# A change to a kernel

A Trainium2 kernel in raw Bass. Each change is traced through the code before it is run; then its result is given, and at the end why.

## The inputs

From the reference program:

~~~python
kernel_name = 'mk_flamingo_gated_d4_seqx_r8_7a48c4'
~~~

The reference program's inputs, by name, type and shape:

~~~text
x: float32 [8, 128, 128]
ctx_1024: float32 [8, 77, 128]
mask_Bx1xS2_ik0: int32 [8, 1, 77]
mask_Bx1xSxS2_ik1: int32 [8, 1, 128, 77]
g_xattn: float32 [4]
g_ffn: float32 [4]
L0_xattn_Wu: float32 [128, 32]
L0_xattn_Wv: float32 [128, 32]
L0_ffn_gate_w: float32 [8, 128]
L0_ffn_wg: float32 [8, 128, 176]
L0_ffn_wu: float32 [8, 128, 176]
L0_ffn_wd: float32 [8, 176, 128]
L0_ffn_swg: float32 [128, 352]
L0_ffn_swu: float32 [128, 352]
L0_ffn_swd: float32 [352, 128]
L1_xattn_Wq: float32 [128, 128]
L1_xattn_bq: float32 [128]
L1_ffn_ln_g: float32 [128]
L1_ffn_ln_b: float32 [128]
L1_ffn_router_w: float32 [128, 8]
L1_ffn_up_W: float32 [8, 128, 512]
L1_ffn_up_b: float32 [8, 512]
L1_ffn_down_W: float32 [8, 512, 128]
L1_ffn_down_b: float32 [8, 128]
L1_ffn_spec0_W: float32 [2, 512, 512]
L1_ffn_spec0_b: float32 [2, 512]
L1_ffn_ln0_g: float32 [2, 512]
L1_ffn_ln0_b: float32 [2, 512]
L1_ffn_spec1a_W: float32 [2, 512, 256]
L1_ffn_spec1a_b: float32 [2, 256]
L1_ffn_spec1b_W: float32 [2, 256, 512]
L1_ffn_spec1b_b: float32 [2, 512]
L1_ffn_ln1_g: float32 [2, 512]
L1_ffn_ln1_b: float32 [2, 512]
L1_ffn_spec2_W: float32 [2, 512, 512]
L1_ffn_spec2_b: float32 [2, 512]
L2_xattn_W: float32 [128, 256]
L2_xattn_b: float32 [128]
L2_ffn_w_gate: float32 [352, 128]
L2_ffn_w_up: float32 [352, 128]
L2_ffn_w_down: float32 [128, 352]
L3_xattn_Wq: float32 [8, 8]
L3_xattn_Wk: float32 [8, 8]
L3_xattn_Wv: float32 [8, 8]
L3_xattn_Wo: float32 [128, 128]
L3_xattn_bo: float32 [128]
L3_ffn_router_w: float32 [128, 8]
L3_ffn_router_b: float32 [8]
L3_ffn_w1: float32 [8, 128, 512]
L3_ffn_b1: float32 [8, 512]
L3_ffn_w2: float32 [8, 512, 128]
L3_ffn_b2: float32 [8, 128]
~~~

## The kernel

This version passes the check below. Parts that the changes do not touch are left out, as marked.

~~~python
import numpy as np
import concourse.bass as bass
from concourse import mybir
from contextlib import ExitStack
B, S, D = 8, 128, 128
T = B * S
KC = 77
NH, DK = 16, 8
R0 = 32
E = 8
HALF = 512
TH = HALF // S
I0 = 176
F1, F2 = 512, 256
F3 = 512
# ... lines 16 to 21 stand in the diff
U0COLS = 4 * I0 + 3 * D
RING = (0, 1, 2, 3, 6, 7)
HELD = ("x_last", "x_gate", "y_copy", "y_back", "y_sum", "y_stats", "y_scale", "x_turn", "x_copy", "q_up", "q_copy",
        "late_scale", "late_stats", "late_norm")
JOBS = ("up", "spec0", "spec1a", "spec1b", "spec2", "turn", "wgt", "spread")
def weave(*lists):
    out = []
# ... lines 29 to 33 left out
def plan():
    areas = []
    at = dict(raw=0)
    def area(unit, kind, base, cols, rows=128):
        raw = at["raw"] if at["raw"] + cols <= RAWCOLS else 0
        at["raw"] = raw + cols
# ... lines 40 to 77 left out
    def dealt(items, more, per):
        out = []
        for s in items:
            out.append(s)
            out += more[:per]
            more = more[per:]
        return out, more
    order = {0: [], 1: [], 3: []}
    before = {0: strips(0), 1: strips(E0P), 3: strips(E0P + E) + strips(E0P + E + 1)}
# ... lines 87 to 122 left out
    def with_weighing(order):
        out, seen, due = [], set(), []
        for s in order:
            out.append(s)
            if s["kind"] == "spread" or s["kind"] == "down" and s["i"] == 3:
# ... lines 128 to 130 left out
                seen.add(key)
# ... lines 132 to 140 left out
    wq = [dict(kind="quantise", layer=1, i=i, k=k) for i in range(7) for k in range(9)]
# ... lines 142 to 206 left out
    for layer in (0, 1, 3):
        for s in before[layer] + order[layer]:
# ... lines 209 to 240 left out
            elif k == "weigh":
                n["weigh"] += 1
                n["add"] += s["e"] > 0
# ... lines 244 to 246 left out
            s.update({c: n[c] for c in ("act", "dve", "hid", "down", "norm", "add")})
# ... lines 248 to 253 left out
def program(nc, a, out):
# ... lines 255 to 292 left out
    with ctx:
        def sb(name, shape, dt=fp32):
            return ctx.enter_context(nc.sbuf_tensor(name, shape, dt))
        def sem(name):
            return ctx.enter_context(nc.semaphore(name))
        X = sb("X", [128, B, D])
        XN = sb("XN", [128, B, D])
        XT = sb("XT", [128, T])
        XTh = sb("XTh", [128, T], fp32r)
        XTl = sb("XTl", [128, T], fp32r)
# ... lines 303 to 320 left out
        XM = nc.alloc_sbuf_tensor_at("XM", [128, B, D], fp32, offset=turned_at + 4 * 2 * NH * KC)
        WGS = nc.alloc_sbuf_tensor_at("WGS", [128, B, 3 * 32], bf16, offset=ctx_at + 4 * 10 * B * E)
        WGT = sb("WGT", [3 * 32, T], bf16)
# ... lines 324 to 327 left out
        ATT = over("ATT", 0, [128, 8 * HALF])
        ATT3 = over("ATT3", 1, [128, 8 * HALF])
        ATT2 = over("ATT2", 2, [128, 8 * HALF])
        QT = [ATT[:, 3 * HALF:4 * HALF], ATT[:, 7 * HALF:8 * HALF]]
        SUB = ATT[:, 0:NH * KC]
        PB = ATT[:, 4 * HALF:4 * HALF + NH * KC]
        PT = ATT2[0:KC, 0:NH * S]
        ON = ATT2[:, 2048:3072]
        ONT = ATT3[:, 1024:2048]
        K3T = ATT3[:, 2048:2048 + B * KC]
        OT = ATT3[:, 3072:4096]
# ... lines 339 to 346 stand in the diff
        HQ = ATT[:, 3072:3072 + 2 * I2]
        HQT = ATT3[:, 0:2 * 3 * S]
        ident = sb("ident", [128, 128])
        identb = sb("identb", [128, 128], bf16)
        ones = sb("ones", [1, 128])
        onesr = sb("onesr", [33, 128], fp32r)
        HM = sb("HM", [128, NH])
# ... lines 354 to 374 left out
        W2S = [sb("W2S0", [128, I2]), sb("W2S1", [128, I2])]
        W2Q = over("W2Q", 3, [128, 2 * I2 + 3 * D])
# ... lines 377 to 392 left out
        RSTD = sb("RSTD", [128, B])
        NM = sb("NM", [128, B])
        NMR = sb("NMR", [128, B])
        MHALF = sb("MHALF", [128, B])
        MX = sb("MX", [128, NH])
        RC = sb("RC", [128, NH])
        RT = nc.alloc_sbuf_tensor_at("RT", [128, 10, B * E], fp32, offset=ctx_at)
        WB = XN[:, :, :].rearrange("p b d -> p (b d)")
        YW = nc.alloc_sbuf_tensor_at("YW", [128, T], fp32, offset=ctx_at)
# ... lines 402 to 407 stand in the diff
        in_w2 = sem("in_w2")
        mask1_in, mask3_in = sem("mask1_in"), sem("mask3_in")
        loaded = [sem(f"loaded{r['n']}") for r in AREAS]
        pool_const, pool_step = sem("pool_const"), sem("pool_step")
        dve_step = sem("dve_step")
        const_copied = sem("const_copied")
        var_ready, rstd_ready, xn_ready = sem("var_ready"), sem("rstd_ready"), sem("xn_ready")
# ... lines 415 to 428 left out
        ont_full, ont_ready, wo_full = sem("ont_full"), sem("ont_ready"), sem("wo_full")
        max_done = sem("max_done")
        cs_ready, cr_full, cr_ready, a2_full = sem("cs_ready"), sem("cr_full"), sem("cr_ready"), sem("a2_full")
        logit_full, dif_ready, gate_exp = sem("logit_full"), sem("dif_ready"), sem("gate_exp")
        wg_ready, wgs_ready = sem("wg_ready"), sem("wgs_ready")
        hi_done, lo_done = sem("hi_done"), sem("lo_done")
# ... lines 435 to 440 stand in the diff
        wq_ready, wq_full, wq_copied, xq_ready = sem("wq_ready"), sem("wq_full"), sem("wq_copied"), sem("xq_ready")
        f2_up, f2_silu, f2_q, f2_t, f2_tc, f2_down = (sem("f2_up"), sem("f2_silu"), sem("f2_q"), sem("f2_t"),
                                                      sem("f2_tc"), sem("f2_down"))
        f2_used, f2_added = sem("f2_used"), sem("f2_added")
        row_ready, rowr_zero, row_high = sem("row_ready"), sem("rowr_zero"), sem("row_high")
        stored = sem("stored")
# ... lines 447 to 494 left out
        for m, name in enumerate(("L2_ffn_w_gate", "L2_ffn_w_up")):
            for c in range(3):
                k = min(128, I2 - 128 * c)
                LAYER2.append((W2R[0:k, m, c, :], a[name][128 * c:128 * c + k, :]))
        LAYER2.append((W2R[:, 2, :, :].rearrange("p c k -> p (c k)")[:, 0:I2], a["L2_ffn_w_down"]))
# ... lines 500 to 502 left out
        def _(sp):
# ... lines 504 to 507 left out
            for r in AREAS:
                if r["after_strip"]:
                    sp.wait_ge(lo_done, r["after_strip"])
                for c, n, src in area_loads(r):
                    dst = RAW[0:r["rows"], r["raw"] + c:r["raw"] + c + n]
                    if len(src.shape) == 3:
                        dst = dst.rearrange("p (c n) -> p c n", c=src.shape[1])
                    sp.dma_start(dst, src).then_inc(loaded[r["n"]], 16)
                if r["unit"] == 1 and r["kind"] == "down_rest":
                    for dst, src in SMALL:
                        sp.dma_start(dst, src).then_inc(in_small, 16)
                if r["unit"] == E0P and r["kind"] == "up":
                    for dst, src in LAYER2:
                        sp.dma_start(dst, src).then_inc(in_w2, 16)
                    sp.wait_ge(y0_full, 2)
                    for dst, src in ROWS:
                        sp.dma_start(dst, src).then_inc(in_rows, 16)
# ... lines 525 to 534 left out
        def _(pool):
# ... lines 536 to 556 left out
            def rstd(*steps):
                for k in steps:
# ... lines 559 to 563 left out
                    step(g.tensor_tensor(RSTD[:, c], VE[:, c], MHALF[:, c], ALU.pow))
                    g.tensor_tensor(NMR[:, c], NM[:, c], RSTD[:, c], ALU.mult).then_inc(rstd_ready, 1)
            def low_part(s):
# ... lines 567 to 569 left out
                g.tensor_tensor(lo, RAW[0:r["rows"], r["raw"] + s["c0"]:r["raw"] + s["c1"]], hi.bitcast(fp32),
                                ALU.subtract).then_inc(lo_done, 1)
            def mixture(layer):
                for s in ORDER[layer]:
                    if s["kind"] == "split":
                        low_part(s)
                    elif s["kind"] in ("spec0", "spec1b"):
                        i = TH * s["h"] + s["i"]
                        pool.wait_ge(tvar_ready, s["norm"])
                        g.tensor_tensor(RSTD[:, i:i + 1], VE[:, i:i + 1], MHALF[:, 0:1], ALU.pow).then_inc(trstd_ready, 1)
                    elif s["kind"] == "weigh" and 0 < s["e"] < E - 1:
# ... lines 581 to 583 left out
                        if s["add"] > 1:
                            pool.wait_ge(y_added, s["add"] - 1)
                        g.tensor_tensor(y, y, YW[:, (d % 2) * HALF:(d % 2 + 1) * HALF], ALU.add).then_inc(y_added, 1)
# ... lines 587 to 589 left out
            def head_keys(layer, kt, some):
                if layer == 1 and 0 in some:
                    pool.wait_ge(heads_ready, 1)
                for b in some:
                    keys = kt[:, b * KC:(b + 1) * KC].rearrange("p (o k) -> p o k", o=1)
                    heads = HG4[:, :].rearrange("p (h o) -> p h o", o=1)
                    g.tensor_tensor(BDK[:, b, :].rearrange("p (h k) -> p h k", h=GH),
                                    keys.to_broadcast([128, GH, KC]), heads.to_broadcast([128, GH, KC]),
                                    ALU.mult).then_inc(bdk_ready, 1)
# ... lines 599 to 617 left out
            for k in range(4):
# ... lines 619 to 623 left out
                g.tensor_tensor(ROWr[32:33, c], ROW[32:33, c], ROWr[32:33, c].bitcast(fp32),
                                ALU.subtract).then_inc(row_ready, 1)
# ... lines 626 to 644 left out
        def _(act):
            s = nc.scalar
            for dst, src in FIRST:
                act.dma_start(dst, src).then_inc(in_first, 16)
            def copy(o, i):
                return s.activation(o, i, ACT.Copy)
            def high_part(s_):
# ... lines 652 to 657 left out
                copy(hi, RAW[0:r["rows"], r["raw"] + s_["c0"]:r["raw"] + s_["c1"]]).then_inc(hi_done, 1)
# ... lines 659 to 674 left out
            def y0_out(h):
                act.wait_ge(y0_full, h + 1)
                copy(XT[:, h * HALF:(h + 1) * HALF], PS[4 + h][:, :]).then_inc(y0_copied, 1)
# ... lines 678 to 681 left out
            def mixture(n, layer):
                for s_ in ORDER[layer]:
# ... lines 684 to 711 left out
                    if kind == "wgt":
                        act.wait_ge(ring_full, j + 1)
                        copy(WGT[:, h * HALF:(h + 1) * HALF], bank[0:96, :]).then_inc(act_freed, 1)
                    elif kind == "spread":
# ... lines 716 to 719 left out
                        copy(WB[:, (d % 2) * HALF:(d % 2 + 1) * HALF], bank[:, :]).then_inc(act_freed, 1)
                    elif kind == "gate_up":
# ... lines 722 to 725 left out
                        s.activation(G[:, k % 4, 0:2 * I0], bank[:, 0:2 * I0], ACT.Silu).then_inc(act_freed, 1)
                    elif kind == "turn0":
                        act.wait_ge(ring_full, j + 1)
                        rows = 128 if i < 2 else 2 * I0 - 256
                        copy(HID[s_["buf"]][0][0:rows, i * HALF:(i + 1) * HALF], bank[0:rows, :]).then_inc(act_high, 1)
                    else:
                        act.wait_ge(ring_full, j + 1)
                        scale = 1.0
# ... lines 734 to 741 left out
                        else:
                            at = 8 * (e % 4) + 4 * (e // 4) + i
                            func = ACT.Gelu if e % 4 == 0 else ACT.Identity
                            scale, bias = LG1[:, at:at + 1], LB1[:, at:at + 1]
                        if s_["hi"] == "act":
                            s.activation(HID[s_["buf"]][0][:, i * HALF:(i + 1) * HALF], bank[:, :], func,
                                         bias=bias, scale=scale)
                        s.activation(bank[:, :], bank[:, :], func, bias=bias, scale=scale).then_inc(act_freed, 1)
            def attention(first, scale):
                g0 = first * NG
                for i in range(B * NG + BACK_LAG - 1):
                    b = first + (i - VALUE_LAG - NG) // NG
                    if b >= first and (i - VALUE_LAG) % NG == 0:
                        act.wait_ge(o_full, b + 1)
                        c = slice((b % 2) * HALF, (b % 2 + 1) * HALF)
                        copy(OT[:, c], PS[6 + b % 2][:, :]).then_inc(ot_ready, 1)
                    g = g0 + i - EVAC_LAG
                    if g0 <= g < g0 + B * NG and g % NG != NG - 1:
                        act.wait_ge(pt_full, g + 1)
                        copy(PT[:, (g % 4) * HALF:(g % 4 + 1) * HALF], PS[3 + g % 2][0:KC, :]).then_inc(pt_act, 1)
                    g = g0 + i
                    if i < B * NG:
# ... lines 764 to 766 left out
                        s.activation(group(PB, g), group(SUB, g), ACT.Exp, scale=scale).then_inc(exp_done, 1)
# ... lines 768 to 787 left out
            def bias_row(k):
# ... lines 789 to 791 left out
                copy(ROWr[0:1, c], ROW[0:1, c])
                copy(ROWr[32:33, c], ROW[32:33, c]).then_inc(row_high, 1)
            def heads_turned(h, bank):
                act.wait_ge(ont_full, h + 1)
                copy(ONT[:, h * HALF:(h + 1) * HALF], bank[:, :]).then_inc(ont_ready, 1)
            for i in range(2):
                act.wait_ge(ctxt_full, i + 1)
                copy(CT[:, i * 4 * KC:(i + 1) * 4 * KC], PS[4 + i][:, 0:4 * KC]).then_inc(ct_ready, 1)
# ... lines 800 to 804 left out
            for i in range(2):
                act.wait_ge(a0_up, i + 1)
                copy(VP0[:, i * 4 * KC:(i + 1) * 4 * KC], PS[2 + i][0:R0, 0:4 * KC]).then_inc(a0_upc, 1)
# ... lines 808 to 810 left out
            for i in range(2):
                act.wait_ge(a0_up, i + 3)
                copy(U0T[:, i * HALF:(i + 1) * HALF], PS[i][0:R0, :]).then_inc(a0_upc, 1)
            for i in range(2):
                act.wait_ge(a0_sub, i + 1)
                c = slice(i * 4 * KC, (i + 1) * 4 * KC)
                s.activation(PB[:, c], SUB[:, c], ACT.Exp, scale=float(R0) ** -0.5).then_inc(a0_exp, 1)
            for i in range(2):
                act.wait_ge(a0_pt, i + 1)
                copy(PT[:, i * HALF:(i + 1) * HALF], PS[6 + i][0:KC, :]).then_inc(a0_ptc, 1)
# ... lines 821 to 831 left out
            copy(CR, PS[1][0:B, 0:D]).then_inc(cr_ready, 1)
            for i in range(2):
                act.wait_ge(k3_full, i + 1)
                copy(K3T[:, i * 4 * KC:(i + 1) * 4 * KC], PS[2 + i][:, 0:4 * KC]).then_inc(k3_ready, 1)
# ... lines 836 to 839 left out
            for i in range(2):
                act.wait_ge(v3_full, i + 1)
                last = copy(V1[:, 4 * i:4 * i + 4, :].rearrange("k b (h d) -> k (b h) d", h=NH)[:, :, 0:DK],
                            PS[4 + i][0:KC, :].rearrange("k (n d) -> k n d", d=DK))
                last.then_inc(v3_ready, 1)
            scaled(6, 1, X, XN)
            act.wait_ge(wq_full, 1)
            copy(W2Q[:, 0:I2], PS[2][:, 0:I2])
            copy(W2Q[:, I2:2 * I2], PS[3][:, 0:I2])
            for c in range(3):
# ... lines 850 to 855 stand in the diff
                    m = t % 2
                    act.wait_ge(f2_up, t + 1)
# ... lines 858 to 873 stand in the diff
            for i in range(2):
                act.wait_ge(q_full, i + 3)
                copy(QT[i], PS[i][:, :]).then_inc(q_ready, 1)
            attention(B, float(D) ** -0.5)
            heads_turned(1, PS[0])
            for h in range(2):
                scaled(8, h, X, XN)
# ... lines 881 to 883 left out
        def _(dve):
# ... lines 885 to 891 left out
            def now(ins):
                step(ins)
                settle()
            def tg(i):
                return TG[:, i:i + 1]
            def moments(h, src):
                for t in range(TH * h, TH * h + TH):
                    step(v.bn_stats(ST[:, t, :], src[:, t, :]))
            def variances(n, h):
# ... lines 901 to 905 left out
                step(v.tensor_scalar(NM[:, c], MV[:, c, 0], -1.0, None, ALU.mult))
                v.tensor_scalar(VE[:, c], MV[:, c, 1], EPS, None, ALU.add).then_inc(var_ready, 1)
                settle()
            def stats(n, h, src):
                moments(h, src)
                variances(n, h)
            def norm(n, src, arrive=None):
                for h in range(2):
                    if arrive:
                        arrive(h)
                    stats(n, h, src)
            def low_of_xt(n, halves=range(2)):
                for h in halves:
                    dve.wait_ge(xth_ready, 2 * n + h + 1)
                    c = slice(h * HALF, (h + 1) * HALF)
                    v.tensor_tensor(XTl[:, c], XT[:, c], XTh[:, c].bitcast(fp32), ALU.subtract).then_inc(xtl_ready, 1)
            def per_token(m, row):
                return m[:, row, :].rearrange("p (t o) -> p t o", o=1).to_broadcast([128, B, E])
            def route(n, layer, k):
# ... lines 925 to 930 left out
                if k == 0:
# ... lines 932 to 934 left out
                    if layer == 3:
                        now(v.tensor_tensor(rt3(9), lg.rearrange("p (t e) -> p t e", e=E),
                                            RB3[:, :].rearrange("p (o e) -> p o e", o=1).to_broadcast([128, B, E]), ALU.add))
# ... lines 938 to 940 left out
                    v.tensor_tensor(rt3(0), rt3(9), per_token(RM, 0), ALU.subtract).then_inc(dif_ready, 1)
                elif k == 1:
                    dve.wait_ge(gate_exp, n + 1)
                    if layer < 3:
                        now(v.tensor_reduce(RM[:, 1, :], rt3(1), AX.X, ALU.add))
                elif k == 2:
                    now(v.reciprocal(RM[:, 2, :], RM[:, 1, :]))
                elif k == 3:
                    now(v.tensor_tensor(rt3(2), rt3(1), per_token(RM, 2), ALU.mult))
                elif k < 16:
# ... lines 951 to 956 left out
                    elif m == 2:
                        now(v.tensor_tensor(rt(4), rt(3), rev, ALU.mult))
# ... lines 959 to 962 left out
                    elif m == 5:
                        now(v.scalar_tensor_tensor(rt(7), rt(5), -1.0e30, rt(scores), ALU.mult, ALU.add))
                elif k == 16:
                    now(v.tensor_tensor(rt(8), rt(5), rt(6), ALU.add))
                elif k == 17:
                    now(v.tensor_tensor(rt(8), rt(8), rt(prob), ALU.mult))
                elif k == 18:
                    now(v.tensor_reduce(RM[:, 0, :], rt3(8), AX.X, ALU.add))
                elif k == 19:
                    if layer == 0:
                        now(v.tensor_scalar(RM[:, 0, :], RM[:, 0, :], 1e-20, None, ALU.add))
                    now(v.reciprocal(RM[:, 1, :], RM[:, 0, :]))
                elif k == 20:
                    now(v.tensor_tensor(rt3(8), rt3(8), per_token(RM, 1), ALU.mult))
                elif k == 21:
                    v.tensor_scalar(WG[:, :], rt(8), tg(4 + layer), None, ALU.mult).then_inc(wg_ready, 1)
# ... lines 979 to 982 left out
                elif k == 23:
                    now(v.tensor_tensor(rt3(8), wg, third(0), ALU.subtract))
                elif k == 24:
                    now(v.tensor_copy(third(1), rt3(8)))
                else:
                    v.tensor_tensor(third(2), rt3(8), third(1), ALU.subtract).then_inc(wgs_ready, 1)
            def mixture(n, layer):
                late = []
                def weigh(s):
# ... lines 992 to 994 left out
                    at = slice((d % 2) * HALF, (d % 2 + 1) * HALF)
                    if e == 0:
                        dst = XT[:, h * HALF:(h + 1) * HALF]
                    else:
                        dst = YW[:, at]
                        if s["add"] > 2:
                            dve.wait_ge(y_added, s["add"] - 2)
                    db = DB1 if layer == 1 else DB3
                    v.scalar_tensor_tensor(dst, PS[4 + d % 2][:, :], db[:, e:e + 1], WB[:, at],
                                           ALU.add, ALU.mult).then_inc(down_free, 1)
                    if e == E - 1:
                        y = XT[:, h * HALF:(h + 1) * HALF]
                        dve.wait_ge(down_free, d)
                        dve.wait_ge(y_added, s["add"] - 1)
                        v.tensor_tensor(y, y, dst, ALU.add).then_inc(y_added, 1)
                def tile_stats(s):
# ... lines 1011 to 1015 left out
                    v.tensor_scalar(VE[:, i:i + 1], MV[:, i, 1:2], EPS, None, ALU.add).then_inc(tvar_ready, 1)
                def tile_scale(s):
# ... lines 1018 to 1020 left out
                    v.tensor_scalar(SN[:, s["h"], s["i"] * F1:(s["i"] + 1) * F1], bank[:, :], MV[:, i, 0:1],
                                    RSTD[:, i:i + 1], ALU.subtract, ALU.mult).then_inc(dve_freed, 1)
                for s in ORDER[layer]:
# ... lines 1024 to 1032 left out
                    elif kind == "gate_up":
# ... lines 1034 to 1038 left out
                        if e == 0:
                            parts = [(0, 2 * I0, tg(4))]
                        else:
                            x = t * E + 2 * e - 2
                            parts = [(m * I0, I0, WG[:, x + m:x + m + 1]) for m in range(2)]
                        for at, width, w in parts:
                            c = slice(at, at + width)
                            last = v.scalar_tensor_tensor(SN[:, s["slot"], i * 2 * I0 + at:i * 2 * I0 + at + width],
                                                          bank[:, c], w, G[:, k % 4, c], ALU.mult, ALU.mult)
                        last.then_inc(dve_freed, 1)
                    elif kind == "turn0":
# ... lines 1050 to 1053 left out
                        v.tensor_tensor(lo, bank[0:rows, :], hi.bitcast(fp32), ALU.subtract).then_inc(split_done, 1)
                    elif kind in ("up", "spec1a", "spec2", "turn"):
# ... lines 1056 to 1060 left out
                        v.tensor_tensor(lo, full, hi.bitcast(fp32), ALU.subtract).then_inc(split_done, 1)
# ... lines 1062 to 1083 left out
            def stream(h):
                return X[:, TH * h:TH * h + TH, :].rearrange("p b d -> p (b d)")
            def y0_summed(h, bank):
                dve.wait_ge(y_turned, h + 1)
                now(v.tensor_tensor(stream(h), bank[:, :], stream(h), ALU.add))
# ... lines 1089 to 1095 left out
            def summed(n):
                def arrive(h):
                    dve.wait_ge(y_turned, 2 * n + h + 1)
                    now(v.tensor_tensor(stream(h), PS[6 + h][:, :], stream(h), ALU.add))
                return arrive
            def gated(full, bank, gain):
                def arrive(h):
                    dve.wait_ge(full, h + 1)
                    now(v.scalar_tensor_tensor(stream(h), PS[bank + h][:, :], gain, stream(h), ALU.mult, ALU.add))
                return arrive
            def stream_plus_norm(h):
                xn = XN[:, TH * h:TH * h + TH, :].rearrange("p b d -> p (b d)")
                return v.scalar_tensor_tensor(stream(h), xn, tg(5), stream(h), ALU.mult, ALU.add)
# ... lines 1109 to 1120 left out
            def attention(first, layer):
# ... lines 1122 to 1127 left out
                def below(g):
# ... lines 1129 to 1132 left out
                    v.tensor_tensor(group(SUB, g).rearrange("p (h k) -> p h k", h=GH), bank(g),
                                    top.to_broadcast([128, GH, KC]), ALU.subtract).then_inc(sub_done, 1)
# ... lines 1135 to 1137 left out
                def weighted(b):
# ... lines 1139 to 1144 left out
                    rc = RC[:, :].rearrange("p (h o) -> p h o", o=1).to_broadcast([128, NH, DK])
                    if layer == 1:
                        now(v.scalar_tensor_tensor(o[:, :, 0:DK], o[:, :, 0:DK], ANY[:, t:t + 1], rc, ALU.mult, ALU.mult))
                        y = X[:, t, :].rearrange("p (h d) -> p h d", h=NH)
                        v.tensor_tensor(y, o[:, :, 0:DK], y, ALU.add).then_inc(o_done, 1)
                        dve.wait_ge(o_done, b + 1)
                    else:
                        v.tensor_tensor(ON[:, t * D:(t + 1) * D].rearrange("p (h d) -> p h d", h=NH), o[:, :, 0:DK],
                                        rc, ALU.mult).then_inc(o_done, 1)
                for i in range(B * NG + WEIGH_LAG):
# ... lines 1155 to 1161 left out
                        evacuate(g)
                    g = g0 + i - WEIGH_LAG + 1
                    if layer == 1 and g == g0 + B * NG - 1:
                        low_of_xt(1, (0,))
                    if g >= g0 and g % NG == NG - 1:
                        weighted(g // NG)
                    if layer == 1:
# ... lines 1169 to 1175 stand in the diff
                per = lambda i: QS[p, i, 0:nb].rearrange("p (b o) -> p b o", o=1).to_broadcast([parts, nb, QB])
                m, q = (x[p, 0:n] for x in (scratch or (QA, QC)))
                if k == 0:
                    now(v.tensor_reduce(QS[p, 0, 0:nb], blk(src), AX.X, ALU.max, apply_absolute_value=True))
                elif k == 1:
                    now(v.tensor_scalar(QS[p, 0, 0:nb], QS[p, 0, 0:nb], 1.0 / 6.0, 1e-12, ALU.mult, ALU.max))
                elif k == 2:
                    now(v.reciprocal(QS[p, 1, 0:nb], QS[p, 0, 0:nb]))
                elif k == 3:
                    now(v.scalar_tensor_tensor(blk(m), blk(src), 1.0 - 2.0 ** -23, per(1), ALU.mult, ALU.mult))
                elif k == 4:
                    now(v.tensor_scalar(q.bitcast(u32), m.bitcast(u32), 0x7F800000, None, ALU.bitwise_and))
                elif k == 5:
                    now(v.tensor_scalar(q, q, 1.5 * 2.0 ** 22, 1.5 * 2.0 ** 22, ALU.mult, ALU.max))
                elif k == 6:
                    now(v.tensor_tensor(m, m, q, ALU.add))
                else:
                    now(v.tensor_tensor(m, m, q, ALU.subtract))
            def quantise(src, n, parts=128, scratch=None):
                for k in range(8):
                    quantise_step(k, src, n, parts, scratch)
            def scaled_back(dst, n, parts=128, scratch=None):
                nb = n // QB
                p = slice(0, parts)
                blk = lambda x: x.rearrange("p (b k) -> p b k", k=QB)
                m = (scratch or (QA, QC))[0][p, 0:n]
                scale = QS[p, 0, 0:nb].rearrange("p (b o) -> p b o", o=1).to_broadcast([parts, nb, QB])
                return v.tensor_tensor(blk(dst), blk(m), scale, ALU.mult)
            def quantise_weights(i, step):
                if i == 0 and step == 0:
                    now(v.tensor_reduce(CS[:, :], CT[:, :].rearrange("p (b k) -> p b k", b=B), AX.X, ALU.add))
                    v.tensor_scalar(CS[:, :], CS[:, :], 1.0 / KC, None, ALU.mult).then_inc(cs_ready, 1)
                    dve.wait_ge(in_w2, 16 * len(LAYER2))
                if i == 0 and step == 0:
                    dve.wait_ge(in_small, SMALL_IN)
                    for m in range(3):
                        last = v.tensor_tensor(BD3[:, m, :].rearrange("p (h e) -> p h e", h=NH),
                                               WQK[:, m * DK:(m + 1) * DK].rearrange("p (o e) -> p o e", o=1).to_broadcast([128, NH, DK]),
                                               HM[:, :].rearrange("p (h o) -> p h o", o=1).to_broadcast([128, NH, DK]), ALU.mult)
                    last.then_inc(bd3_ready, 1)
                if i < 6:
                    k = min(128, I2 - 128 * (i % 3))
                    w = W2R[0:k, i // 3, i % 3, :]
                    if step < 8:
                        quantise_step(step, w, D, k, W2S)
                    else:
                        now(scaled_back(w, D, k, W2S))
                else:
                    w = W2R[:, 2, :, :].rearrange("p c k -> p (c k)")[:, 0:I2]
                    if step < 8:
                        quantise_step(step, w, I2, 128, W2S)
                    else:
                        scaled_back(w, I2, 128, W2S).then_inc(wq_ready, 1)
# ... lines 1229 to 1238 left out
            now(v.tensor_scalar(ANY[:, :], ANY[:, :], tg(1), None, ALU.mult))
            v.tensor_scalar(MB1[:, :], MI[:, :], 0.0, MASKED, ALU.is_equal, ALU.mult).then_inc(const_copied, 1)
            dve.wait_ge(const_copied, 2)
            for i in range(2):
                dve.wait_ge(a0_s, i + 1)
                now(v.tensor_reduce(MX[:, 4 * i:4 * i + 4], PS[4 + i][:, 0:4 * KC].rearrange("p (b k) -> p b k", b=4), AX.X, ALU.max))
                v.tensor_tensor(SUB[:, i * 4 * KC:(i + 1) * 4 * KC].rearrange("p (b k) -> p b k", b=4),
                                PS[4 + i][:, 0:4 * KC].rearrange("p (b k) -> p b k", b=4),
                                MX[:, 4 * i:4 * i + 4].rearrange("p (b o) -> p b o", o=1).to_broadcast([128, 4, KC]),
                                ALU.subtract).then_inc(a0_sub, 1)
            dve.wait_ge(a0_exp, 2)
            now(v.tensor_reduce(RC[:, 0:B], PB[:, 0:B * KC].rearrange("p (b k) -> p b k", b=B), AX.X, ALU.add))
            now(v.reciprocal(RC[:, 8:8 + B], RC[:, 0:B]))
            now(v.tensor_scalar(RC[:, 0:B], RC[:, 8:8 + B], tg(0), None, ALU.mult))
            def weighted_values(h):
                dve.wait_ge(a0_o, h + 1)
                for t in range(TH):
                    b = TH * h + t
                    step(v.scalar_tensor_tensor(X[:, b, :], PS[h][:, t * D:(t + 1) * D], RC[:, b:b + 1], X[:, b, :],
                                                ALU.mult, ALU.add))
# ... lines 1259 to 1267 left out
            summed(1)(1)
            stats(5, 1, X)
            dve.wait_ge(mask3_in, 16)
            now(v.tensor_scalar(MB3[:, :], MI[:, :], 0.0, MASKED, ALU.is_equal, ALU.mult))
            norm(6, X, gated(a2_full, 0, tg(2)))
            for h in range(2):
                dve.wait_ge(xn_ready, 6 * B + TH * (h + 1))
# ... lines 1275 to 1301 stand in the diff
            low_of_xt(2, (0,))
            mixture(2, 3)
            for h in range(2):
                dve.wait_ge(y_turned, 4 + h + 1)
                v.tensor_tensor(stream(h), PS[6 + h][:, :], stream(h), ALU.add).then_inc(x_done, 1)
        @block.tensor
        def _(pe):
            t_ = nc.tensor
            def mm(o, l, r, start=True, stop=True):
                return t_.matmul(o, l, r, start=start, stop=stop)
            def mm3(o, l, r, start, stop):
                mm(o, l[0], r[0], start, False)
                mm(o, l[0], r[1], False, False)
                return mm(o, l[1], r[0], False, stop)
            def keep_clock(n, bank=PS[5]):
                for _ in range(n):
                    mm(bank[:, :], identb[:, :], MB1[:, 0:HALF])
            def turn(k, src, ready, halves=range(2), bank=None):
                for h in halves:
                    full = PS[6 + h] if bank is None else bank
                    for t in range(TH):
                        i = TH * h + t
                        ready(i)
                        last = t_.transpose(full[:, t * S:(t + 1) * S], src(i), ident[:, :])
                    last.then_inc(xnt_full, 1)
            def y0_back(h, bank):
                pe.wait_ge(y0_copied, h + 1)
                for t in range(TH):
                    at = h * HALF + t * S
                    last = t_.transpose(bank[:, t * D:(t + 1) * D], XT[:, at:at + S], ident[:, :])
                last.then_inc(y_turned, 1)
            def queries(h, bank):
                pe.wait_ge(in_small, SMALL_IN)
                pe.wait_ge(xt_ready, 4 + h + 1)
                mm(bank[:, :], WQ1[:, :], XT[:, h * HALF:(h + 1) * HALF]).then_inc(q_full, 1)
            def normed(n, buf):
                return lambda i: buf[:, i, :], lambda i: pe.wait_ge(xn_ready, TH * NORM_STEP[n, i // TH] + i % TH + 1)
            def logits(n, w, k):
                for t in range(B):
                    if t % TH == 0:
                        pe.wait_ge(xt_ready, 2 * k + t // TH + 1)
                    last = mm(PS[4][:, t * E:(t + 1) * E], XT[:, t * S:(t + 1) * S], w)
                last.then_inc(logit_full, 1)
            def mixture(n, layer, first_xtl):
# ... lines 1346 to 1355 left out
                for s in ORDER[layer]:
                    kind = s["kind"]
                    if kind in ("split", "quantise", "route", "weigh") or kind in HELD:
# ... lines 1359 to 1369 left out
                    if kind == "second":
                        k, src = (3, normed(4, XM)) if layer == 1 else (7, normed(8, XN))
                        turn(k, *src, halves=(1,), bank=PS[5])
                        continue
                    if kind == "scores":
                        k, w = (3, RW1) if layer == 1 else (7, RW3)
                        if layer == 3:
                            keep_clock(6, PS[4])
# ... lines 1378 to 1388 left out
                    if kind == "gate_up":
                        if i == 0:
                            pe.wait_ge(xtl_ready, first_xtl + h + 1)
                        xt = cols(x, i * S, S)
# ... lines 1393 to 1395 left out
                    elif kind == "turn0":
# ... lines 1397 to 1401 left out
                        for t in range(TH):
                            at = t * 2 * I0 + i * 128
                            last = t_.transpose(o[0:rows, t * S:(t + 1) * S], SN[:, s["slot"], at:at + rows], ident[:, :])
# ... lines 1405 to 1420 left out
                    elif kind in ("spec1a", "spec2"):
# ... lines 1422 to 1424 left out
                        for f in range(4):
                            if i == 0:
                                pe.wait_ge(split_done, hidden_ready(u, h, ("up",), f))
                            at = f * width + i * 128
                            last = mm3(o[:, :], weights(r, at, at + 128), cols(HID[h], f * HALF, HALF), f == 0, f == 3)
                        last.then_inc(ring_full, 1)
                    elif kind in ("spec0", "spec1b"):
                        r = use("inner")
                        if kind == "spec0":
                            src, buf, nf, at, row = "up", h, 4, 0, e // 4
                        else:
                            src, buf, nf, at, row = "spec1a", 2 + h, 2, 4 * F2, 2 + e // 4
# ... lines 1437 to 1440 left out
                        for f in range(nf):
                            if e == 0 and h == 0 and i == 0 and f == nf - 1:
                                keep_clock(7, PS[4])
                            if i == 0:
                                pe.wait_ge(split_done, hidden_ready(u, h, (src,), f))
# ... lines 1446 to 1448 left out
                    elif kind == "turn":
# ... lines 1450 to 1453 left out
                        for t in range(TH):
                            at = t * F1 + i * 128
# ... lines 1456 to 1484 left out
            def turn_back(n, halves=range(2)):
                for b in [TH * h + t for h in halves for t in range(TH)]:
                    if b % TH == 0:
                        pe.wait_ge(y_added, (LAST1 if n == 1 else LAST3)["add"] - 1 + b // TH)
# ... lines 1489 to 1491 left out
            def attention(first, mb):
# ... lines 1493 to 1507 left out
                def masked(g):
                    t = g // NG - first
                    mask = mb[:, t * KC:(t + 1) * KC].rearrange("p (o k) -> p o k", o=1).to_broadcast([128, GH, KC])
                    mm(score_bank(g).rearrange("p (h k) -> p h k", h=GH), identb[:, :], mask, False, True).then_inc(s_full, 1)
# ... lines 1512 to 1528 left out
                def values(g):
# ... lines 1530 to 1534 left out
                    for m in range(GH):
                        h = (g % NG) * GH + m
                        c = slice(h * (DK + 1), (h + 1) * (DK + 1))
                        at = (g % 4) * HALF + m * S
# ... lines 1539 to 1541 left out
                def values_back(b):
                    pe.wait_ge(ot_ready, b + 1)
                    for k in range(NG):
                        at = (b % 2) * HALF + k * S
# ... lines 1546 to 1581 left out
            def heads_turned(h, bank):
                pe.wait_ge(o_done, B + TH * (h + 1))
                for t in range(TH):
                    b = TH * h + t
                    last = t_.transpose(bank[:, t * S:(t + 1) * S], ON[:, b * D:(b + 1) * D], ident[:, :])
                last.then_inc(ont_full, 1)
            def projected(h):
# ... lines 1589 to 1591 left out
                for t in range(TH):
                    mm(out3(t), ones[:, :], BO3[:, :], t == 0, False)
                pe.wait_ge(ont_ready, h + 1)
                for t in range(TH):
                    b = TH * h + t
                    last = mm(out3(t), ONT[:, b * S:(b + 1) * S], WO3[:, :], False, t == TH - 1)
# ... lines 1598 to 1604 left out
            for i in range(2):
# ... lines 1606 to 1609 left out
                mm(PS[2 + i][0:R0, 0:4 * KC], Wv[:, :], CT[:, i * 4 * KC:(i + 1) * 4 * KC]).then_inc(a0_up, 1)
            for i in range(2):
                pe.wait_ge(xt_ready, i + 1)
                mm(PS[i][0:R0, :], Wu[:, :], XT[:, i * HALF:(i + 1) * HALF]).then_inc(a0_up, 1)
            pe.wait_ge(const_copied, 2)
            pe.wait_ge(a0_upc, 2)
            keep_clock(2, PS[2])
            pe.wait_ge(a0_upc, 4)
            for b in range(B):
                last = mm(PS[4 + b // 4][:, (b % 4) * KC:(b % 4 + 1) * KC], U0T[:, b * S:(b + 1) * S], VP0[:, b * KC:(b + 1) * KC])
                if b % 4 == 3:
                    last.then_inc(a0_s, 1)
            keep_clock(4, PS[2])
            for b in range(B):
                pe.wait_ge(a0_exp, b // 4 + 1)
                last = t_.transpose(PS[6 + b // 4][0:KC, (b % 4) * S:(b % 4 + 1) * S], PB[:, b * KC:(b + 1) * KC], ident[:, :])
                if b % 4 == 3:
                    last.then_inc(a0_pt, 1)
            keep_clock(1, PS[2])
            for b in range(B):
                pe.wait_ge(a0_ptc, b // 4 + 1)
                last = mm(PS[b // 4][:, (b % 4) * D:(b % 4 + 1) * D], PT[:, b * S:(b + 1) * S], CTX[:, b, :])
                if b % 4 == 3:
                    last.then_inc(a0_o, 1)
            keep_clock(12)
            turn(1, *normed(1, XN), halves=(0,))
            keep_clock(7)
# ... lines 1637 to 1645 left out
            mm(PS[1][0:B, 0:D], CS[:, :], W2A[:, D:2 * D], True, False)
            mm(PS[1][0:B, 0:D], ones[:, 0:B], B2A[:, :], False, True).then_inc(cr_full, 1)
            out2 = lambda t: PS[t // TH][:, (t % TH) * D:(t % TH + 1) * D]
            def context_part(h):
                for t in range(TH * h, TH * h + TH):
                    mm(out2(t), ident[0:B, t:t + 1].to_broadcast([B, S]), CR, t % TH == 0, False)
            def stream_part(h):
                pe.wait_ge(xt_ready, 8 + h + 1)
                for t in range(TH * h, TH * h + TH):
                    last = mm(out2(t), XT[:, t * S:(t + 1) * S], W2A[:, 0:D], False, t % TH == TH - 1)
                last.then_inc(a2_full, 1)
            pe.wait_ge(bd3_ready, 1)
            for i in range(2):
                mm(PS[2 + i][:, 0:4 * KC], BD3[:, 1, :], CT[:, i * 4 * KC:(i + 1) * 4 * KC]).then_inc(k3_full, 1)
# ... lines 1660 to 1662 left out
            keep_clock(7)
            turn(4, *normed(5, XN), halves=(0,))
            context_part(1)
            keep_clock(2)
            stream_part(0)
            keep_clock(6)
            turn(4, *normed(5, XN), halves=(1,))
            for b in range(TH):
                last = mm(PS[4][0:KC, b * D:(b + 1) * D], CT[:, b * KC:(b + 1) * KC], BD3[:, 2, :])
            last.then_inc(v3_full, 1)
            stream_part(1)
            for b in range(TH, B):
                last = mm(PS[5][0:KC, (b - TH) * D:(b - TH + 1) * D], CT[:, b * KC:(b + 1) * KC], BD3[:, 2, :])
# ... lines 1676 to 1679 left out
            for m in range(2):
                for c in range(3):
                    k = min(128, I2 - 128 * c)
                    t_.transpose(PS[2 + m][:, c * 128:c * 128 + k], W2R[0:k, m, c, :], ident[0:k, 0:k])
            wd = W2R[:, 2, :, :].rearrange("p c k -> p (c k)")
            for c in range(3):
                k = min(128, I2 - 128 * c)
# ... lines 1687 to 1690 left out
            keep_clock(14)
            turn(5, *quantised, halves=(0,))
            pe.wait_ge(wq_copied, 1)
            def up2(p):
                if p % 2 == 0:
                    pe.wait_ge(xt_ready, 10 + p // 2 + 1)
                for t in (2 * p, 2 * p + 1):
                    m = 2 * (t % 2)
                    if p >= 1:
                        pe.wait_ge(f2_used, t - 1)
                    mm(PS[m][:, 0:I2], XT[:, t * S:(t + 1) * S], W2Q[:, 0:I2])
# ... lines 1702 to 1710 stand in the diff
                pe.wait_ge(f2_q, p + 1)
                for t in (2 * p, 2 * p + 1):
                    for c in range(3):
                        k = min(128, I2 - 128 * c)
                        last = t_.transpose(PS[4 + t % 2][0:k, c * S:(c + 1) * S],
                                            HQ[:, (t % 2) * I2 + c * 128:(t % 2) * I2 + c * 128 + k], ident[:, :])
                    last.then_inc(f2_t, 1)
                for t in (2 * p, 2 * p + 1):
                    pe.wait_ge(f2_tc, t + 1)
# ... lines 1720 to 1729 stand in the diff
                mm(PS[i][:, :], BD3[:, 0, :], XT[:, i * HALF:(i + 1) * HALF]).then_inc(q_full, 1)
            pe.wait_ge(v3_ready, 2)
            pe.wait_ge(q_ready, 4)
            attention(B, MB3)
            heads_turned(1, PS[0])
            projected(1)
            keep_clock(8)
# ... lines 1737 to 1749 left out
def layouts(x):
# ... lines 1751 to 1758 left out
    r["L0_gate_T"] = c(x["L0_ffn_gate_w"].T)
    r["L1_Wq_T"] = c(x["L1_xattn_Wq"].T)
# ... lines 1761 to 1768 left out
    r["L2_W_T"] = c(np.concatenate([w[:, 0:D].T, w[:, D:].T], axis=1))
    r["L2_b_row"] = c(x["L2_xattn_b"].reshape(1, -1))
    r["L3_WqkvT_heads"] = c(np.tile(np.concatenate([x[f"L3_xattn_W{k}"].T for k in "qkv"], axis=1), (NH, 1)))
    r["L3_Wo_T"] = c(x["L3_xattn_Wo"].T)
    r["L3_bo_row"] = c(x["L3_xattn_bo"].reshape(1, -1))
    r["L1_down_b_T"] = c(x["L1_ffn_down_b"].T)
    r["L3_b2_T"] = c(x["L3_ffn_b2"].T)
    r["L3_b1_cols"] = cols(x["L3_ffn_b1"])
    return r
def kernel(**inputs):
# ... lines 1779 to 1785 left out
    out = nc.dram_tensor("out", (B, S, D), mybir.dt.float32, kind="ExternalOutput").ap()
# ... lines 1787 to 1789 left out
~~~

## The check

Each version is built for the chip and then run in the instruction-level simulator with its race detector on. The run must end, and the outputs must be finite and agree with the reference within bounds. A version can fail by a data race, a semaphore race, a deadlock, NaN or inf, wrong values, a read of memory that it has not written, or a refusal by the build. The simulator fills memory that was never written with NaN and refuses most reads of bytes that still belong to an earlier tile.

## Change 1, to the kernel above

~~~diff
--- before.py
+++ after.py
@@ -16,6 +16,7 @@
 I2 = 352
 QB = 16
 EPS = 1e-5
+MAGIC = 2.0 ** 22 - 4.0
 MASKED = -1.0e30
 RAWCOLS, WCOLS = 3072, 6144
 E0P = 5
@@ -339,8 +340,8 @@
         U0T = ATT2[0:R0, 2048:2048 + T]
         VP0 = ATT3[0:R0, 0:B * KC]
         CR = G[0:B, 0, 0:D]
-        QA = ATT[:, 0:T]
-        QC = ATT[:, 1024:2048]
+        QA = ATT[:, 0:2 * I2]
+        QC = ATT[:, 2 * I2:4 * I2]
         QD = ATT[:, 2048:3072]
         XQ = ATT2[:, 0:T]
         HG = ATT2[:, 1024:1024 + 2 * I2]
@@ -402,6 +403,7 @@
         RM = sb("RM", [128, 4, B])
         WG = sb("WG", [128, B * E])
         QS = sb("QS", [128, 2, 64])
+        QSP = [QS, ATT[:, 3840:3968].rearrange("p (i b) -> p i b", i=2)]
         PS = [ctx.enter_context(nc.psum_tensor(f"PS{i}", [128, HALF], fp32)) for i in range(8)]
         in_x, in_ctx, in_first, in_small = sem("in_x"), sem("in_ctx"), sem("in_first"), sem("in_small")
         in_rows = sem("in_rows")
@@ -435,6 +437,7 @@
         y0_full, y0_copied, y_turned = sem("y0_full"), sem("y0_copied"), sem("y_turned")
         y_added, x_done = sem("y_added"), sem("x_done")
         act_high = sem("act_high")
+        unit_ready, size_ready = sem("unit_ready"), sem("size_ready")
         ring_full, act_freed, dve_freed = sem("ring_full"), sem("act_freed"), sem("dve_freed")
         split_done, down_full, down_free = sem("split_done"), sem("down_full"), sem("down_free")
         tvar_ready, trstd_ready = sem("tvar_ready"), sem("trstd_ready")
@@ -850,6 +853,7 @@
                 k = min(128, I2 - 128 * c)
                 last = copy(W2Q[0:k, 2 * I2 + c * D:2 * I2 + (c + 1) * D], PS[4][0:k, c * D:(c + 1) * D])
             last.then_inc(wq_copied, 1)
+            s.activation(HG[:, 0:1], RSTD[:, 0:1], ACT.Silu)
             turned(5, halves=(0,))
             def silu(p):
                 for t in (2 * p, 2 * p + 1):
@@ -858,16 +862,26 @@
                     if p >= 1:
                         act.wait_ge(f2_used, t - 1)
                     s.activation(HG[:, m * I2:(m + 1) * I2], PS[2 * m][:, 0:I2], ACT.Silu).then_inc(f2_silu, 1)
+            def sizes(p):
+                act.wait_ge(unit_ready, p + 1)
+                s.activation(QC, QA, ACT.Abs, scale=MAGIC).then_inc(size_ready, 1)
+            def quantised_out(t):
+                m = 3 * S * (t % 2)
+                act.wait_ge(f2_t, t + 1)
+                copy(HQT[:, m:m + 2 * S], PS[4 + t % 2][:, 0:2 * S])
+                copy(HQT[0:I2 - 256, m + 2 * S:m + 3 * S], PS[4 + t % 2][0:I2 - 256, 2 * S:3 * S]).then_inc(f2_tc, 1)
             silu(0)
             turned(5, halves=(1,))
-            for p in range(B // 2):
+            silu(1)
+            sizes(0)
+            for p in range(1, B // 2):
                 if p + 1 < B // 2:
                     silu(p + 1)
-                for t in (2 * p, 2 * p + 1):
-                    m = 3 * S * (t % 2)
-                    act.wait_ge(f2_t, t + 1)
-                    copy(HQT[:, m:m + 2 * S], PS[4 + t % 2][:, 0:2 * S])
-                    copy(HQT[0:I2 - 256, m + 2 * S:m + 3 * S], PS[4 + t % 2][0:I2 - 256, 2 * S:3 * S]).then_inc(f2_tc, 1)
+                quantised_out(2 * p - 2)
+                sizes(p)
+                quantised_out(2 * p - 1)
+            quantised_out(B - 2)
+            quantised_out(B - 1)
             for h in range(2):
                 scaled(7, h, X, XN)
             turned(6)
@@ -1169,7 +1183,7 @@
                         second_half_normed(i)
                         first_half_normed(i - (TH * NG + WEIGH_LAG - 2))
                 settle()
-            def quantise_step(k, src, n, parts=128, scratch=None):
+            def quantise_step(k, src, n, parts=128, scratch=None, QS=QS):
                 nb = n // QB
                 p = slice(0, parts)
                 blk = lambda x: x.rearrange("p (b k) -> p b k", k=QB)
@@ -1275,27 +1289,47 @@
                 quantise(XN[:, TH * h:TH * h + TH, :].rearrange("p b d -> p (b d)"), HALF)
                 scaled_back(XQ[:, h * HALF:(h + 1) * HALF], HALF).then_inc(xq_ready, 1)
                 dve.wait_ge(xq_ready, h + 1)
-            def down_added(p):
-                dve.wait_ge(f2_down, 2 * p + 2)
-                for t in (2 * p, 2 * p + 1):
-                    v.scalar_tensor_tensor(X[:, t, :], PS[6 + t % 2][:, 0:D], tg(6), X[:, t, :],
-                                           ALU.mult, ALU.add).then_inc(f2_added, 1)
-                dve.wait_ge(f2_added, 2 * p + 2)
-            for p in range(B // 2):
+            def half_added(h):
+                dve.wait_ge(f2_down, TH * (h + 1))
+                v.scalar_tensor_tensor(stream(h), PS[6 + h][:, :], tg(6), stream(h), ALU.mult, ALU.add).then_inc(f2_added, 1)
+                dve.wait_ge(f2_added, h + 1)
+            def gated_pair(p):
                 for t in (2 * p, 2 * p + 1):
                     dve.wait_ge(f2_silu, t + 1)
                     m = t % 2
                     v.tensor_tensor(QD[:, m * I2:(m + 1) * I2], HG[:, m * I2:(m + 1) * I2], PS[2 * m + 1][:, 0:I2],
                                     ALU.mult).then_inc(f2_used, 1)
                 dve.wait_ge(f2_used, 2 * p + 2)
-                quantise(QD[:, 0:2 * I2], 2 * I2)
+                for k in range(3):
+                    quantise_step(k, QD[:, 0:2 * I2], 2 * I2, QS=QSP[p % 2])
+            def units(p):
+                blk = lambda x: x.rearrange("p (b k) -> p b k", k=QB)
+                nb = 2 * I2 // QB
+                per = QSP[p % 2][:, 1, 0:nb].rearrange("p (b o) -> p b o", o=1).to_broadcast([128, nb, QB])
+                v.scalar_tensor_tensor(blk(QA), blk(QD[:, 0:2 * I2]), 1.0 - 2.0 ** -23, per,
+                                       ALU.mult, ALU.mult).then_inc(unit_ready, 1)
+                dve.wait_ge(unit_ready, p + 1)
+            def rounded(p):
+                blk = lambda x: x.rearrange("p (b k) -> p b k", k=QB)
+                nb = 2 * I2 // QB
+                scale = QSP[p % 2][:, 0, 0:nb].rearrange("p (b o) -> p b o", o=1).to_broadcast([128, nb, QB])
+                dve.wait_ge(size_ready, p + 1)
+                now(v.scalar_tensor_tensor(QA, QC, 1.5 * MAGIC, QA, ALU.max, ALU.add))
+                now(v.scalar_tensor_tensor(QA, QC, 1.5 * MAGIC, QA, ALU.max, ALU.subtract))
                 if p >= 1:
-                    down_added(p - 1)
                     dve.wait_ge(f2_t, 2 * p)
-                scaled_back(HQ, 2 * I2).then_inc(f2_q, 1)
+                v.scalar_tensor_tensor(blk(HQ), blk(QA), -1.0, scale, ALU.mult, ALU.mult).then_inc(f2_q, 1)
                 dve.wait_ge(f2_q, p + 1)
+            gated_pair(0)
+            for p in range(B // 2):
+                units(p)
+                if p + 1 < B // 2:
+                    gated_pair(p + 1)
+                else:
+                    half_added(0)
+                rounded(p)
             stats(7, 0, X)
-            down_added(B // 2 - 1)
+            half_added(1)
             stats(7, 1, X)
             attention(B, 3)
             norm(8, X, gated(wo_full, 2, tg(3)))
@@ -1702,9 +1736,11 @@
                     mm(PS[m + 1][:, 0:I2], XT[:, t * S:(t + 1) * S], W2Q[:, I2:2 * I2]).then_inc(f2_up, 1)
             up2(0)
             turn(5, *quantised, halves=(1,))
+            up2(1)
             for p in range(B // 2):
-                if p + 1 < B // 2:
-                    up2(p + 1)
+                if p + 2 < B // 2:
+                    keep_clock(12)
+                    up2(p + 2)
                 if p == 0:
                     pe.wait_ge(xt_ready, 12)
                 keep_clock((12, 12, 14, 18)[p])
@@ -1720,10 +1756,10 @@
                     for c in range(3):
                         k = min(128, I2 - 128 * c)
                         at = 3 * S * (t % 2) + c * S
-                        last = mm(PS[6 + t % 2][:, 0:D], HQT[0:k, at:at + S], W2Q[0:k, 2 * I2 + c * D:2 * I2 + (c + 1) * D], c == 0, c == 2)
+                        last = mm(PS[6 + t // TH][:, (t % TH) * D:(t % TH + 1) * D], HQT[0:k, at:at + S], W2Q[0:k, 2 * I2 + c * D:2 * I2 + (c + 1) * D], c == 0, c == 2)
                     last.then_inc(f2_down, 1)
             keep_clock(16)
-            pe.wait_ge(f2_added, B)
+            pe.wait_ge(f2_added, 2)
             turn(6, *normed(7, XN))
             for i in range(2):
                 pe.wait_ge(xt_ready, 12 + i + 1)
~~~

### Trace

1. The hunks, in order.
 - `MAGIC = 2.0 ** 22 - 4.0`: a new constant.
 - `QA`, `QC`: now ATT columns 0:704 and 704:1408 (were 0:1024 and 1024:2048).
 - `QSP`: `QS` plus a view of ATT columns 3840:3968.
 - Two semaphores: `unit_ready`, `size_ready`.
 - ScalarE: a dummy Silu into `HG[:, 0:1]`; `sizes`, `quantised_out`; a reordered pair loop.
 - `quantise_step` gains a `QS` parameter.
 - VectorE: `half_added`, `gated_pair`, `units`, `rounded`; a new loop.
 - TensorE: `up2` runs two pairs ahead; down outputs go to `PS[6 + t // TH]`, columns `(t % TH) * D`; the final wait becomes `f2_added` >= 2.

2. Do the new views overlap? I2 = 352, so 2*I2 = 704. QA is 0:704, QC 704:1408, QD 2048:3072 (704 used), HQ 3072:3776, and QSP[1] 3840:3968, 128 columns shaped [128, 2, 64]. With nb = 704/16 = 44 <= 64, these are disjoint inside ATT. HG is in ATT2 1024:1728, XQ in ATT2 0:1024, and HQT in ATT3 0:768.
 Which other users take QA/QC with the default scratch? `quantise(XN..., HALF)` uses n = 512 <= 704. Weight quantisation passes `W2S`. All fit.

3. Does `QS=QS` as a default bind correctly? The def runs in the VectorE block, where the enclosing `QS` exists; defaults evaluate in the enclosing scope. `quantise` passes `scratch` positionally and leaves QS default, and `scaled_back` still uses the outer QS. QSP[1]'s slice 0 is written by step 0, then read by steps 1 and 2; no read comes before a write. This closes.

4. Arithmetic. Old: m = x*(1-2^-23)/scale; q = max(exponent power * 1.5*2^22, 1.5*2^22); (m+q)-q.
 New: QC = |MAGIC*m|; the scalar is 1.5*MAGIC. The first operation is max(QC, 1.5*MAGIC) + m, the second is max(QC, 1.5*MAGIC) - (m+q) = -rounded, and the last multiplies by -1 and the scale. Signs agree.
 Is max(MAGIC*|m|, 1.5*MAGIC) a proper magic number? The scale is max/6, so |m| <= 6 approximately. For |m| < 2, old q = 1.5*2^22, whose binade [2^22, 2^23) has ulp 0.5. For 2 <= |m| < 4, q = 3*2^22, ulp 1; for 4 to 6, q = 6*2^22, ulp 2. These are the e2m1 grids.
 New: for |m| <= 1.5, q = 1.5*2^22 - 6, an integer in [2^22, 2^23): ulp 0.5, and q is a multiple of 0.5. For 1.5 < |m| < 2, q = |m|*(2^22-4), below 2^23-8 and a multiple of 0.5 once rounded to fp32. Its sum with m stays under 2^23. Step 0.5 holds.
 At |m| = 2, q = 2^23-8 and m+q = 2^23-6, exact. For m slightly above 2, such as 2.25, q = 2.25*2^22-9, above 2^23: ulp 1, q an integer, good. For m between 2 and 2+2^-19*2, q is just below 2^23 with ulp 0.5, and m rounds to 2 anyway. Negative m near -2.25 gives m+q above 2^23 once |m| exceeds about 2.000003; at q slightly above 2^23 the sum falls below it and step 0.5 applies, yet m is then about -2 and rounds to -2.0. The zone is q < 2^23+2.25, i.e. |m| < 2+3e-6, harmless.
 At 4: q = 2^24-16, and the sum stays below 2^24. Just above 4 the same argument applies.

5. Ties. Old ties round to even of (m+q)/ulp. With q a fixed 1.5*2^22 = 3*2^21, even in ulp units, a tie goes to even. New: for |m| <= 1.5, q/0.5 = 3*2^22-12, even: same. For 1.5 < |m| < 2 the tie at 1.75 has q = 1.75*2^22-7, and q/0.5 = 3.5*2^22-14, even. At 2.5: q = 2.5*2^22-10, even. At 3.5: 3.5*2^22-14, even. At 5: q = 5*2^22-20, in units of 2 an even 5*2^21-10. Parity is kept for ties; the factor (1-2^-23) already moves exact quotients. Is non-tie rounding disturbed by q's own rounding? Each use takes the same stored QC, so q cancels exactly. The subtraction of nearby values is exact. Values agree.

6. ScalarE `ACT.Abs` with scale: output fp32, fma(x, scale, 0). The Trainium skill on ScalarE lists abs as filler in every set, so no extra table is implied. Rounded MAGIC*m is a single rounding; any low-bit error would only move q on its grid. Near a tie it could change parity, but exact ties are rare. Does the dummy Silu read an initialised `RSTD`? RSTD is written by GpSimd long before. Is that read ordered against later GpSimd writes of RSTD[:, 0]? Before it, `scaled(6, 1, X, XN)` uses norm 6, and the next `rstd` writes are norm 7, whose VectorE variances follow `half_added(0)`, hence f2_down, f2_tc and ScalarE work after the Silu. ScalarE is in order and f2_tc increments come after it. The read of norm 6's RSTD was ordered by rstd/xn waits: `scaled`'s printed body is left out, but XN's half 1 depends on it.

7. Does the dummy Silu's write to HG[:, 0:1] clash? Among the attention's views, HG columns 1024:1728 of ATT2 were last used before by ON (2048+) or PT (0:2048 in attention 0 / layer 1). PT readers ended well before; the wait on `wq_full`, a TensorE increment after those matmuls, orders them. silu(0) then overwrites the same cell on the same engine: both writes are ScalarE, and `act.wait_ge(f2_up, 1)` stands between. f2_up comes from TensorE after `turn(5)` half 0 and the wait for xt_ready 11, which `turned(5, halves=(0,))` increments on ScalarE after the dummy. So the order closes through a semaphore.

8. PSUM and HG reuse. up2(p), p >= 1, waits `f2_used >= t-1`: for t = 2, 1, so tile 0's product has read PS[1]. PS[0] was read by silu on tile 0 and by f2_silu before f2_used. silu(1) at t = 2 waits f2_used >= 1 for HG slot 0. Good. For t = 7, f2_used >= 6: tile 5. Good.
 keep_clock defaults to `PS[5]`. New `keep_clock(12)` before up2(p+2) writes PS[5]. At p = 0 this precedes the transposes of pair 0, and the turn(5, half 1) result in PS[7] is separate. At p = 1, PS[5] holds tile 1's transposes, which `quantised_out(1)` reads on ScalarE. Is that ordered before keep_clock? In TensorE order, pair 0's down loop waits `f2_tc >= 2` before tile 1's matmuls; f2_tc 2 follows the copy from PS[5]. Good. At p = 2 f2_tc 4 was waited. Closed.

9. Down outputs. Tiles 0..3 go to PS[6] and 4..7 to PS[7]. Within PS[6], each tile opens with `c == 0` start, clearing bits over the bank; tiles are sequential and earlier ones finished, so their data stay. PS[6] and PS[7] held turn(5) results: half 0 in PS[6], read by `turned(5, (0,))`; half 1 in PS[7], read before xt_ready 12, and TensorE at p = 0 waits xt_ready 12. Good. `half_added(0)` reads PS[6] after f2_down >= 4, while TensorE is on PS[7] at earliest. `turn(6)` half 0 to PS[6] and half 1 to PS[7] follow f2_added >= 2. Closed.

10. Deadlock, by hand.
 - VectorE: gated_pair(0) (f2_silu 2), units(0), gated_pair(1) (f2_silu 4), rounded(0) (size_ready 1), f2_q 1; units(1), gated_pair(2) (f2_silu 6), rounded(1) (size_ready 2, f2_t 2); units(2), gated_pair(3), rounded(2) (f2_t 4); units(3), half_added(0) (f2_down 4), rounded(3) (size_ready 4, f2_t 6).
 - ScalarE: silu0, silu1, sizes0, then silu2, out0, sizes1, out1, silu3, out2, sizes2, out3, [p = 3] out4, sizes3, out5, out6, out7.
 - TensorE: up0, up1, then p = 0: up2(2), f2_q 1, transposes 0,1, down 0,1; p = 1: up2(3), f2_q 2, and so on.
 
 silu(2) needs up2(2), which needs f2_used 3 and 4 from gated_pair(1): available. out0 needs f2_t 1, from f2_q 1, from rounded(0), size_ready 1: available. sizes1 needs unit_ready 2, from units(1) after rounded(0): available. silu(3) needs up2(3), issued after down of tiles 0,1, needing f2_tc 2 = out1, issued before silu(3). It also needs f2_used 6, from gated_pair(2), needing silu(2). Good. rounded(1) needs sizes1, issued. out2 needs f2_q 2; gated_pair(2) precedes it and needs only f2_silu 6. gated_pair(3) needs silu(3): issued before out2. half_added(0) needs f2_down 4, i.e. f2_tc 4 = out3, before out4 and sizes3; out3 needs f2_t 4 from f2_q 2. But sizes2 precedes out3 and needs units(2), which is after rounded(1): good. out4 needs f2_q 3 from rounded(2), before half_added(0). No cycle.

11. Races on shared SBUF.
 - QA: units(p+1) writes after rounded(p) on VectorE, with f2_q waited; sizes(p) read QA before size_ready. QC: sizes(p+1) writes after unit_ready p+2, which follows rounded(p).
 - QD: gated_pair(p+1) overwrites after units(p), `unit_ready` waited.
 - HQ: rounded(p) waits f2_t 2p, so transposes of pair p-1 finished.
 - HQT: slot t%2 at out2 must follow the down of tile 0. f2_t 3 is issued by TensorE after tile 0's and 1's down matmuls; matmuls complete in program order, so f2_t 3 carries it.
 - PS[4]: the transposes of tile 2 follow f2_tc 1. Good.
 - QSP: gated_pair(p+2) writes set p%2 after rounded(p) with its f2_q wait. QSP[0] = QS, last used by XQ's scaled_back, waited.
 - QSP[1] at ATT 3840:3968 lies in QT[1] (ATT 3584:4096). QT[1] is ATT[:, 7*512:8*512] = 3584:4096. QT writes for layer 3 follow q_full 3 and later, i.e. after f2_added 2, after rounded(3). Its old readers in layer 1 ended long before.
 - X: half_added(0) writes tiles 0..3 ahead of rounded(3); `now`/waits precede stats.

12. PB is ATT 2048:3280, SUB ATT 0:1232: next used by attention, later. GpSimd's instruction is untouched. `v.scalar_tensor_tensor` with 3-D views and a broadcast is already the shape of step 3, and `1.5 * MAGIC` is an immediate; ALU.max then ALU.subtract are plain fp32 operations. The in-place outputs to QA are elementwise same-address.
 
13. Forecast: a pass. The riskiest new access is `keep_clock(12)` over PS[5] at p = 1, closed by `pe.wait_ge(f2_tc, t + 1)` for tile 1. What stays open is only the `Abs` rounding at exact ties and the left-out `scaled` body.

Verdict before the run: it passes the check (chance of passing: 80 in 100).

### Result

The version passed the check.

## Why change 1 passed

A near version failed with a data race:

~~~text
PsumBankConflict: PSUM bank conflict (core 0): PE WRITE(PS6) and the earlier DVE READ(PS6) both use PSUM bank 6, partitions 0-31, and nothing orders them: the earlier instruction is DVE instruction #800 and engine PE is only synchronized with DVE instructions through #799.
[cut]
~~~

From that version to this one:

~~~diff
--- before.py
+++ after.py
@@ -1290,10 +1290,8 @@
                 scaled_back(XQ[:, h * HALF:(h + 1) * HALF], HALF).then_inc(xq_ready, 1)
                 dve.wait_ge(xq_ready, h + 1)
-            def down_added(p):
-                dve.wait_ge(f2_down, 2 * p + 2)
-                for t in (2 * p, 2 * p + 1):
-                    v.scalar_tensor_tensor(X[:, t, :], PS[6 + t % 2][:, 0:D], tg(6), X[:, t, :],
-                                           ALU.mult, ALU.add).then_inc(f2_added, 1)
-                dve.wait_ge(f2_added, 2 * p + 2)
+            def half_added(h):
+                dve.wait_ge(f2_down, TH * (h + 1))
+                v.scalar_tensor_tensor(stream(h), PS[6 + h][:, :], tg(6), stream(h), ALU.mult, ALU.add).then_inc(f2_added, 1)
+                dve.wait_ge(f2_added, h + 1)
             def gated_pair(p):
                 for t in (2 * p, 2 * p + 1):
@@ -1329,10 +1327,8 @@
                     gated_pair(p + 1)
                 else:
-                    down_added(p - 1)
+                    half_added(0)
                 rounded(p)
-                if 1 <= p < B // 2 - 1:
-                    down_added(p - 1)
             stats(7, 0, X)
-            down_added(B // 2 - 1)
+            half_added(1)
             stats(7, 1, X)
             attention(B, 3)
@@ -1761,8 +1757,8 @@
                         k = min(128, I2 - 128 * c)
                         at = 3 * S * (t % 2) + c * S
-                        last = mm(PS[6 + t % 2][:, 0:D], HQT[0:k, at:at + S], W2Q[0:k, 2 * I2 + c * D:2 * I2 + (c + 1) * D], c == 0, c == 2)
+                        last = mm(PS[6 + t // TH][:, (t % TH) * D:(t % TH + 1) * D], HQT[0:k, at:at + S], W2Q[0:k, 2 * I2 + c * D:2 * I2 + (c + 1) * D], c == 0, c == 2)
                     last.then_inc(f2_down, 1)
             keep_clock(16)
-            pe.wait_ge(f2_added, B)
+            pe.wait_ge(f2_added, 2)
             turn(6, *normed(7, XN))
             for i in range(2):
~~~

The easiest place to break is the reuse of PSUM bank 6 by the down products while VectorE still reads it. In the near version tiles alternate over `PS[6 + t % 2]`, and for p = 1 and 2 `down_added(p - 1)` runs after `rounded(p)`. `rounded(p)` increments `f2_q`, and after `pe.wait_ge(f2_q, p + 1)` TensorE waits only for `f2_tc` before it writes pair p into banks 6 and 7. Nothing makes its first write, tile 2p into bank 6, wait for the read of pair p-1. The message says this: PE WRITE(PS6) against DVE READ(PS6), DVE #800, with PE synchronized only through #799. Likely #799 is the `f2_q` write and #800 the first read in `down_added`.

In the original kernel `down_added(p - 1)` stood before the `f2_q` increment.

Here `PS[6 + t // TH][:, (t % TH) * D:(t % TH + 1) * D]` gives tiles 0 to 3 bank 6 and tiles 4 to 7 bank 7. `half_added(0)` waits `f2_down` >= 4, after which the down products write only bank 7. `pe.wait_ge(f2_added, 2)` holds `turn(6, ...)` until both halves are read. The rule, that two engines' accesses to one bank and quadrant need an order, comes from the message and from the Trainium skill on PSUM.

On a chip. No chip run of this version is shown, and a pass in the simulator leaves that open.

The trace in hindsight. The forecast was right. Step 9 decided it: one bank per half, `half_added(0)` after `f2_down` >= 4, and `turn(6)` after `f2_added` >= 2.

Step 4, "m between 2 and 2+2^-19*2": q = |m|*(2^22-4) reaches 2^23 at about 2+2^-19.

Step 6, "Near a tie it could change parity": at 1.75, 2.5, 3.5 and 5 the product with MAGIC is exact in fp32, and smaller ties use the constant. Step 13's doubt on the rounding at ties falls with it, provided that `ACT.Abs` itself returns the product unchanged.

Step 8, "At p = 2 f2_tc 4 was waited": the wait is there, but it covers the older `keep_clock((12, 12, 14, 18)[p])`; the added `keep_clock(12)` runs only for p = 0 and 1.

Step 7, "last used before by ON (2048+)": `ON` is ATT2 columns 2048:3072 and never held HG's 1024:1728; of the two views named there, only `PT` covers them.

Steps 6 and 7 rested on the left-out bodies of `scaled` and `turned`; the pass supports them in the simulator.

To carry over. When a change moves a PSUM read later than the increment that releases the next producer, trace whether TensorE can write that bank before the read. Where tiles get new banks, check the last read of each bank against the next write to it.
